# Per-chunk buffers for the q/k high and low parts, with the store and row-load order on the sync queue rearranged

A Trainium2 kernel in raw Bass, reviewed for correctness before it was run.

## The reference

~~~python
import numpy as np
import jax
import jax.numpy as jnp
def _softmax(x, axis=-1):
    return jax.nn.softmax(x, axis=axis)
def _gelu(x):
    return jax.nn.gelu(x, approximate=True)
def _silu(x):
    return jax.nn.silu(x)
def _sigmoid(x):
    return jax.nn.sigmoid(x)
def _layernorm(x, axis=-1, eps=1e-05):
    m = jnp.mean(x, axis=axis, keepdims=True)
    v = jnp.var(x, axis=axis, keepdims=True)
    return (x - m) / jnp.sqrt(v + eps)
def _scatter_add(tgt, idx, src, axis=0):
    return tgt.at[idx].add(src)
def _segment_sum(src, seg, n):
    return jax.ops.segment_sum(src, seg, n)
kernel_name = 'mk_sandwich_d1_jaxref_r8_9dc564'
def setup_inputs(seed: int=0):
    np.random.seed(seed)
    _w = jnp.asarray
    def _L0_attn_setup():
        import jax, jax.numpy as jnp
        import numpy as np
        D_MODEL = 128
        NHEAD = 16
        D_K = D_MODEL // NHEAD
        MAX_REL = 128
        key = jax.random.key(seed)
        ks = jax.random.split(key, 6)
        B, S = (4, 256)
        s = 1.0 / np.sqrt(D_MODEL)
        x = jax.random.normal(ks[0], (B, S, D_MODEL), dtype=jnp.float32)
        W_qkv = jax.random.normal(ks[1], (D_MODEL, 3 * D_MODEL), dtype=jnp.float32) * s
        b_qkv = jnp.zeros((3 * D_MODEL,), dtype=jnp.float32)
        W_out = jax.random.normal(ks[2], (D_MODEL, D_MODEL), dtype=jnp.float32) * s
        b_out = jnp.zeros((D_MODEL,), dtype=jnp.float32)
        rel_bias = jax.random.normal(ks[3], (2 * MAX_REL + 1, NHEAD), dtype=jnp.float32) * 0.02
        return {'x': x, 'W_qkv': W_qkv, 'b_qkv': b_qkv, 'W_out': W_out, 'b_out': b_out, 'rel_bias': rel_bias}
    _L0_attn_in = _L0_attn_setup()
    def _L0_ffn_setup():
        import jax, jax.numpy as jnp
        import numpy as np
        D_IN, D_HID = (128, 512)
        def _ternary(key, shape):
            return jax.random.randint(key, shape, -1, 2).astype(jnp.float32)
        def _tlin(x, w, s):
            return jnp.einsum('bsi,oi->bso', x, w) * s
        key = jax.random.key(seed)
        ks = jax.random.split(key, 12)
        inv = lambda fan: 1.0 / np.sqrt(fan).astype(np.float32)
        return {'x': jax.random.normal(ks[0], (4, 256, D_IN), dtype=jnp.float32), 'w1_w': _ternary(ks[1], (D_HID, D_IN)), 'w1_s': jax.random.uniform(ks[2], (D_HID,), dtype=jnp.float32) * inv(D_IN), 'w2_w': _ternary(ks[3], (D_HID, D_IN)), 'w2_s': jax.random.uniform(ks[4], (D_HID,), dtype=jnp.float32) * inv(D_IN), 'h1_w': _ternary(ks[5], (D_HID, D_HID)), 'h1_s': jax.random.uniform(ks[6], (D_HID,), dtype=jnp.float32) * inv(D_HID), 'h2_w': _ternary(ks[7], (D_HID, D_HID)), 'h2_s': jax.random.uniform(ks[8], (D_HID,), dtype=jnp.float32) * inv(D_HID), 'w3_w': _ternary(ks[9], (D_IN, D_HID)), 'w3_s': jax.random.uniform(ks[10], (D_IN,), dtype=jnp.float32) * inv(D_HID)}
    _L0_ffn_in = _L0_ffn_setup()
    _d = {'L0_attn_x': _L0_attn_in['x'], 'L0_attn_W_qkv': _L0_attn_in['W_qkv'], 'L0_attn_b_qkv': _L0_attn_in['b_qkv'], 'L0_attn_W_out': _L0_attn_in['W_out'], 'L0_attn_b_out': _L0_attn_in['b_out'], 'L0_attn_rel_bias': _L0_attn_in['rel_bias'], 'L0_ffn_w1_w': _L0_ffn_in['w1_w'], 'L0_ffn_w1_s': _L0_ffn_in['w1_s'], 'L0_ffn_w2_w': _L0_ffn_in['w2_w'], 'L0_ffn_w2_s': _L0_ffn_in['w2_s'], 'L0_ffn_h1_w': _L0_ffn_in['h1_w'], 'L0_ffn_h1_s': _L0_ffn_in['h1_s'], 'L0_ffn_h2_w': _L0_ffn_in['h2_w'], 'L0_ffn_h2_s': _L0_ffn_in['h2_s'], 'L0_ffn_w3_w': _L0_ffn_in['w3_w'], 'L0_ffn_w3_s': _L0_ffn_in['w3_s']}
    _x0 = _d['L0_attn_x']
    _d['L0_attn_x'] = jax.random.normal(jax.random.fold_in(jax.random.key(seed), 1), (8, 256, 128), dtype=_x0.dtype)
    del _x0
    return _d
def reference(L0_attn_x, L0_attn_W_qkv, L0_attn_b_qkv, L0_attn_W_out, L0_attn_b_out, L0_attn_rel_bias, L0_ffn_w1_w, L0_ffn_w1_s, L0_ffn_w2_w, L0_ffn_w2_s, L0_ffn_h1_w, L0_ffn_h1_s, L0_ffn_h2_w, L0_ffn_h2_s, L0_ffn_w3_w, L0_ffn_w3_s):
    def _L0_attn_ref(x, W_qkv, b_qkv, W_out, b_out, rel_bias):
        import jax, jax.numpy as jnp
        import numpy as np
        D_MODEL = 128
        NHEAD = 16
        D_K = D_MODEL // NHEAD
        MAX_REL = 128
        B, S, D = x.shape
        qkv = x @ W_qkv + b_qkv
        qkv = qkv.reshape(B, S, 3, NHEAD, D_K)
        q, k, v = (qkv[:, :, 0], qkv[:, :, 1], qkv[:, :, 2])
        scores = jnp.einsum('bihd,bjhd->bhij', q, k) / jnp.sqrt(jnp.float32(D_K))
        idxs = jnp.arange(S)
        rel = jnp.clip(idxs[:, None] - idxs[None, :] + MAX_REL, 0, 2 * MAX_REL)
        bias = rel_bias[rel]
        scores = scores + jnp.transpose(bias, (2, 0, 1))[None]
        attn = jax.nn.softmax(scores, axis=-1)
        out = jnp.einsum('bhij,bjhd->bihd', attn, v).reshape(B, S, D)
        return out @ W_out + b_out
    def _L0_ffn_ref(x, w1_w, w1_s, w2_w, w2_s, h1_w, h1_s, h2_w, h2_s, w3_w, w3_s):
        import jax, jax.numpy as jnp
        import numpy as np
        D_IN, D_HID = (128, 512)
        def _ternary(key, shape):
            return jax.random.randint(key, shape, -1, 2).astype(jnp.float32)
        def _tlin(x, w, s):
            return jnp.einsum('bsi,oi->bso', x, w) * s
        h = jax.nn.silu(_tlin(x, w1_w, w1_s)) * _tlin(x, w2_w, w2_s)
        h = jax.nn.gelu(_tlin(h, h1_w, h1_s), approximate=False)
        h = jax.nn.gelu(_tlin(h, h2_w, h2_s), approximate=False)
        return _tlin(h, w3_w, w3_s)
    x = L0_attn_x
    x = x + _layernorm(_L0_attn_ref(_layernorm(x, axis=-1), L0_attn_W_qkv, L0_attn_b_qkv, L0_attn_W_out, L0_attn_b_out, L0_attn_rel_bias), axis=-1)
    x = x + _layernorm(_L0_ffn_ref(_layernorm(x, axis=-1), L0_ffn_w1_w, L0_ffn_w1_s, L0_ffn_w2_w, L0_ffn_w2_s, L0_ffn_h1_w, L0_ffn_h1_s, L0_ffn_h2_w, L0_ffn_h2_s, L0_ffn_w3_w, L0_ffn_w3_s), axis=-1)
    return x
_drawn_inputs = setup_inputs
def setup_inputs(seed=0):
    import zlib
    import numpy as np
    out = dict(_drawn_inputs(seed))
    spreads = {'L0_attn_b_qkv': (0.0, 0.1), 'L0_attn_b_out': (0.0, 0.1)}
    factors = {'L0_attn_rel_bias': 7.081}
    for name, (base, spread) in spreads.items():
        noise = np.random.default_rng([zlib.crc32(name.encode()), seed]).standard_normal(out[name].shape)
        drawn = base * np.exp(spread * noise) if base else spread * noise
        out[name] = jnp.asarray(drawn.astype(out[name].dtype))
    for name, factor in factors.items():
        out[name] = (out[name] * factor).astype(out[name].dtype)
    return out
~~~

## The kernel before

This version passed the check below.

Parts that the change does not touch are left out, as marked.

~~~python
import concourse.bass as bass
from concourse import mybir
from contextlib import ExitStack
F32 = mybir.dt.float32
F32R = mybir.dt.float32r
I32 = mybir.dt.int32
AX = mybir.AxisListType
ALU = mybir.AluOpType
ACT = mybir.ActivationFunctionType
B, S, D = 8, 256, 128
H, DK = 16, 8
HID = 512
P = 128
EPS = 1e-5
TOK = B * S
NT = TOK // P
TPB = S // P
MAX_REL = 128
REL = 2 * MAX_REL + 1
WIN = P + S
EXT = WIN + P - 1
CH = 512
NCH = TOK // CH
TPC = CH // P
NK = HID // P
PAIRS = H // 2
GROUPS = H // 4
HALF = H // 2
PARTS = 4
KROWS = PARTS * DK
VC = DK + 1
PADS = 128
PRING = 4
W1, W2, W_H1, W_H2, W3 = 0, HID, 2 * HID, 2 * HID + NK * HID, 2 * HID + 2 * NK * HID
WCOLS = W3 + NK * D
WPIECE = 512
def windows(ap, start, step, count, width):
    return bass.AP(tensor=ap.tensor, offset=ap.offset + start, ap=[list(ap.ap[0]), [step, count], [1, width]])
def reverse(ap):
    n = ap.shape[-1]
    return bass.AP(tensor=ap.tensor, offset=ap.offset + n - 1, ap=[list(ap.ap[0]), [-1, n]])
def reverse_rows(ap):
    (row, m), (_, n) = ap.ap[1], ap.ap[2]
    return bass.AP(tensor=ap.tensor, offset=ap.offset + n - 1, ap=[list(ap.ap[0]), [row, m], [-1, n]])
def twice(ap):
    return bass.AP(tensor=ap.tensor, offset=ap.offset, ap=[list(ap.ap[0]), [0, 2], list(ap.ap[1])])
def build(nc, x, wq, wk, wv, bq, bk, bv, wo, bo, ext, ext_max, w1, s1, w2, s2, h1, h1s, h2, h2s, w3, w3s,
          ident_in, out):
    ctx = ExitStack()
    with ctx:
        def sb(name, shape, dt=F32):
            return ctx.enter_context(nc.sbuf_tensor(name, shape, dt))
        def sem(name):
            return ctx.enter_context(nc.semaphore(name))
        ident = sb("ident", [P, P])
        identr = sb("identr", [P, P], F32R)
        wq_sb = sb("wq_sb", [P, D])
        wk_sb = sb("wk_sb", [P, D])
        wv_sb = sb("wv_sb", [P, D])
        wo_sb = sb("wo_sb", [P, D])
        bq_sb = sb("bq_sb", [P, 2])
        bv_bc = sb("bv_bc", [P, D])
        bo_bc = sb("bo_bc", [P, D])
        xs = sb("xs", [P, NT, D])
        stats = sb("stats", [P, TPC, 6])
        mv = sb("mv", [P, NT, 2])
        rstd = sb("rstd", [P, NT])
        mhalf = sb("mhalf", [P, TPC])
        xn = sb("xn", [P, TPC, D])
        xT = sb("xT", [P, CH])
        z_parts = sb("z_parts", [P, 2, TOK], F32R)
        qk_hi = z_parts[:, 0, :].rearrange("p (a i n) -> p a i n", a=2, i=2)
        qk_lo = z_parts[:, 1, :].rearrange("p (a i n) -> p a i n", a=2, i=2)
        room = sb("room", [P, 2 * NK * (TOK + CH)], F32R)
        table = room[:, 0:2 * H * WIN].rearrange("p (a h c) -> p a h c", a=2, h=H)
        rows_at = 2 * H * WIN
        q_rows = room[:, rows_at:rows_at + 2 * HALF * S].rearrange(
            "p (a h n) -> p a h n", a=2, h=HALF)
        k_rows = room[:, rows_at + 2 * HALF * S:rows_at + 4 * HALF * S].rearrange(
            "p (a h n) -> p a h n", a=2, h=HALF)
        g_parts = room[:, 0:2 * NK * TOK].rearrange("p (a k n) -> p a k n", a=2, k=NK)
        a1_parts = room[:, 2 * NK * TOK:2 * NK * (TOK + CH)].rearrange("p (a k n) -> p a k n", a=2, k=NK)
        vx = sb("vx", [P, NT, H, VC])
        v_near = sb("v_near", [P, 2, TPB, H, VC])
        big = sb("big", [P, NK * TOK])
        bias_max = big[:, 0:H * WIN].rearrange("p (h c) -> p h c", h=H)
        pad = sb("pad", [P, PADS])
        mx = sb("mx", [P, TPB, H])
        mrow = sb("mrow", [HALF, 2, S], F32R)
        ring = sb("ring", [P, PRING * 4 * S])
        probs = ring[:, :].rearrange("p (a k j n) -> p a k j n", a=PRING, k=2, j=2)
        bias_raw = ring[:, 0:2 * 4 * WIN].rearrange("p (a h c) -> p a h c", a=2, h=4)
        oT = big[:, H * WIN:H * WIN + 2 * GROUPS * S].rearrange(
            "p (a g n) -> p a g n", a=2, g=GROUPS)
        qk_f = big[:, H * WIN:H * WIN + 4 * CH].rearrange("p (a i n) -> p a i n", a=2, i=2)
        rsum = sb("rsum", [P, H])
        on = sb("on", [P, TPB, D])
        onT = sb("onT", [P, S])
        y_and_z = sb("y_and_z", [P, 2 * TPB * D])
        y = y_and_z[:, 0:TPB * D].rearrange("p (t d) -> p t d", t=TPB)
        z = y_and_z[:, TPB * D:2 * TPB * D].rearrange("p (t d) -> p t d", t=TPB)
        w_hi = sb("w_hi", [P, WCOLS], F32R)
        w_lo = big[:, 0:WCOLS]
        w_low_max = sb("w_low_max", [P, WCOLS // WPIECE])
        w_low_top = sb("w_low_top", [P, 1])
        w_low_any = sb("w_low_any", [1, 1])
        hs = sb("hs", [P, 4, NK])
        w3s_sb = sb("w3s_sb", [P, 1])
        act_f = ring[:, 0:2 * NK * CH].rearrange("p (a k n) -> p a k n", a=2, k=NK)
        gate = sb("gate", [P, 2, CH])
        y3T = y_and_z[:, 0:CH]
        x_norm = (xn, y_and_z[:, :].rearrange("p (t d) -> p t d", t=TPC))
        st = [ctx.enter_context(nc.psum_tensor(f"st{i}", [P, 2, 2 * S], F32)) for i in range(2)]
        ms = [ctx.enter_context(nc.psum_tensor(f"ms{i}", [P, 2, S], F32)) for i in range(2)]
        pv = ctx.enter_context(nc.psum_tensor("pv", [P, 512], F32))
        misc = ctx.enter_context(nc.psum_tensor("misc", [P, 512], F32))
        bank = [st[0][:, 0, :], st[0][:, 1, :], st[1][:, 0, :], st[1][:, 1, :],
                ms[0][:, :, :].rearrange("p a n -> p (a n)"), ms[1][:, :, :].rearrange("p a n -> p (a n)"),
                pv[:, :], misc[:, :]]
        TBANK, QBANK, KBANK = (0, 4), (1, 5), (2, 7)
        HBANK = ((0, 1, 2, 3), (4, 5, 6, 3))
        q_dram = nc.dram_tensor("q_parts", (2, P, TOK), F32, kind="Internal").ap()
        k_dram = nc.dram_tensor("k_parts", (3, P, TOK), F32, kind="Internal").ap()
        x_in = [sem(f"x_in{c}") for c in range(NCH)]
        qkv_w_in = sem("qkv_w_in")
        out_w_in = sem("out_w_in")
        max_bias_in = sem("max_bias_in")
        raw_in = [sem(f"raw_in{i}") for i in range(2)]
        scales_in = sem("scales_in")
        ffn_w_in = [sem(f"ffn_w_in{i}") for i in range(5)]
        const_set = sem("const_set")
        psum_zeroed = sem("psum_zeroed")
        bq_scaled = sem("bq_scaled")
        identr_set = sem("identr_set")
        ones_set = sem("ones_set")
        table_hi_set = sem("table_hi_set")
        table_lo_set = sem("table_lo_set")
        dve_order = sem("dve_order")
        var_set = sem("var_set")
        rstd_set = sem("rstd_set")
        xn_set = sem("xn_set")
        xnT_ready = sem("xnT_ready")
        xT_set = sem("xT_set")
        q_ready = sem("q_ready")
        k_ready = sem("k_ready")
        v_ready = sem("v_ready")
        qk_f_set = sem("qk_f_set")
        qk_hi_set = sem("qk_hi_set")
        qk_lo_set = sem("qk_lo_set")
        v_set = sem("v_set")
        parts_out = [sem(f"parts_out{i}") for i in range(2)]
        rows_in = [[sem(f"rows_in{i}{p}") for p in range(2)] for i in range(2)]
        mrow_in = [sem(f"mrow_in{i}") for i in range(2)]
# ... lines 154 to 182 left out
        gate_set = sem("gate_set")
        g_hi_set = sem("g_hi_set")
        g_lo_pool = sem("g_lo_pool")
        g_lo_dve = sem("g_lo_dve")
        a1_ready = sem("a1_ready")
        a1_set = sem("a1_set")
        a1_hi_set = sem("a1_hi_set")
        a1_lo_set = sem("a1_lo_set")
        a2_ready = sem("a2_ready")
        a2_set = sem("a2_set")
        a2_hi_set = sem("a2_hi_set")
        a2_lo_set = sem("a2_lo_set")
        y3_ready = sem("y3_ready")
        y3T_set = sem("y3T_set")
        y3_back = sem("y3_back")
        y3_set = sem("y3_set")
        y3_norm = sem("y3_norm")
        out_set = sem("out_set")
        out_done = sem("out_done")
        block = ctx.enter_context(nc.Block())
        def layer_parts(c, i, k):
            if i == 0:
                return a1_parts[:, 0, k, :], a1_parts[:, 1, k, :]
            tok = bass.ds(c * CH, CH)
            return g_parts[:, 0, k, tok], g_parts[:, 1, k, tok]
        ROW_DMAS = PARTS
        PARTS_OUT = 5 * 16
        def load_table(eng, g):
            eng.dma_start(bias_raw[:, g % 2, :, :],
                          bass.AP(tensor=ext.tensor, offset=4 * g * EXT,
                                  ap=[[1, P], [EXT, 4], [1, WIN]])).then_inc(raw_in[g % 2], 16)
        scale = float(1.0 / DK ** 0.5)
        def matrix_of(piece):
            return sum(piece * WPIECE >= at for at in (W2, W_H1, W_H2, W3))
        WPIECES = WCOLS // WPIECE
        PIECES_AT = ((), (0, 1), (), (2,), (3, 4), (5,), (6, 7), (8, 9, 10))
        @block.sync
        def _(sp):
            xv = x.rearrange("(t p) d -> p t d", p=P)
            for c, (dst, src) in enumerate(((ident, ident_in), (wq_sb, wq), (wk_sb, wk), (wv_sb, wv))):
                sp.dma_start(xs[:, c * TPC:(c + 1) * TPC, :], xv[:, c * TPC:(c + 1) * TPC, :]).then_inc(x_in[c], 16)
                sp.dma_start(dst[:, :], src).then_inc(qkv_w_in, 16)
            for g in range(2):
                sp.wait_ge(raw_in[g], 16)
            sp.dma_start(bias_max[:, :, :], bass.AP(tensor=ext_max.tensor, offset=0,
                                                    ap=[[1, P], [EXT, H], [1, WIN]])).then_inc(max_bias_in, 16)
            def store_parts(c):
                par, tok = c % 2, slice(c * CH, (c + 1) * CH)
                sp.wait_ge(qk_hi_set, c * 2 + 2)
                sp.dma_start(q_dram[0, :, tok], qk_hi[:, par, 0, :].bitcast(F32)).then_inc(parts_out[par], 16)
                for plane in (0, 2):
                    sp.dma_start(k_dram[plane, :, tok], qk_hi[:, par, 1, :].bitcast(F32)).then_inc(parts_out[par], 16)
                sp.wait_ge(qk_lo_set, c * 2 + 2)
                sp.dma_start(q_dram[1, :, tok], qk_lo[:, par, 0, :].bitcast(F32)).then_inc(parts_out[par], 16)
                sp.dma_start(k_dram[1, :, tok], qk_lo[:, par, 1, :].bitcast(F32)).then_inc(parts_out[par], 16)
            def load_rows(b, par, half):
                for c in range(0, PARTS, 2):
                    r = 2 * 32 * half + DK * c
                    for rows, dram, part in ((q_rows, q_dram, 0), (k_rows, k_dram, c // 2)):
                        src = bass.AP(tensor=dram.tensor, offset=(part * P + half * HALF) * TOK + b * S,
                                      ap=[[H * TOK, 2 * DK], [TOK, HALF], [1, S]])
                        sp.dma_start(rows[r:r + 2 * DK, par, :, :].bitcast(F32), src).then_inc(rows_in[half][par], 16)
            store_parts(0)
            sp.wait_ge(parts_out[0], PARTS_OUT)
            for half in range(2):
                load_rows(0, 0, half)
            for g in (2, 3):
                sp.wait_ge(table_lo_set, g - 1)
                load_table(sp, g)
                if g == 2:
                    store_parts(1)
                    for half in range(2):
                        load_rows(1, 1, half)
            store_parts(2)
            store_parts(3)
            for par in range(2):
                sp.wait_ge(parts_out[par], NCH // 2 * PARTS_OUT)
            def load_mrow(b, par, half):
                sp.wait_ge(mrow_set, b * 2 + 1 + half)
                r = 64 * half + KROWS
                sp.dma_start(q_rows[r:r + 1, par, :, :].bitcast(F32), mrow[:, half, :].bitcast(F32)).then_inc(mrow_in[half], 16)
            load_mrow(0, 0, 0)
            def batch(b, par, more=True, ahead=True):
                load_mrow(b, par, 1)
                if ahead:
                    sp.wait_ge(st_ready, b * PAIRS + PAIRS // 2)
                    load_rows(b + 2, par, 0)
                if more:
                    load_mrow(b + 1, 1 - par, 0)
                if ahead:
                    sp.wait_ge(st_ready, b * PAIRS + PAIRS)
                    load_rows(b + 2, par, 1)
            with sp.Fori(0, (B - 2) // 2) as i:
                batch(i * 2, 0)
                batch(i * 2 + 1, 1)
            batch(B - 2, 0, ahead=False)
            batch(B - 1, 1, more=False, ahead=False)
            ov = out.rearrange("(t p) d -> p t d", p=P)
            for i, (dst, src) in enumerate(((hs[:, 0, :], s1), (hs[:, 1, :], s2), (hs[:, 2, :], h1s), (hs[:, 3, :], h2s),
                                              (w3s_sb[:, :], w3s))):
                sp.dma_start(dst, src).then_inc(scales_in, 16)
            sp.wait_ge(ms_read, B * 2 * PAIRS)
            for i, (at, src) in enumerate(((W1, w1), (W2, w2), (W_H1, h1), (W_H2, h2), (W3, w3))):
                sp.dma_start(w_lo[:, at:at + src.shape[-1]], src).then_inc(ffn_w_in[i], 16)
            with sp.Fori(0, NCH) as c:
                sp.wait_ge(out_set, c + 1)
                sp.dma_start(ov[:, bass.ds(c * TPC, TPC), :], xs[:, bass.ds(c * TPC, TPC), :]).then_inc(out_done, 16)
            sp.wait_ge(out_done, NCH * 16)
        @block.gpsimd
        def _(pool):
            nc.gpsimd.memset(mhalf[:, :], -0.5).then_inc(const_set, 1)
            pool.wait_ge(const_set, 1)
            def inv_std(n, width, at=0):
                pool.wait_ge(var_set, n)
                nc.gpsimd.tensor_tensor(rstd[:, at:at + width], mv[:, at:at + width, 1], mhalf[:, 0:width],
                                        ALU.pow).then_inc(rstd_set, 1)
            for c in range(NCH):
                inv_std(c + 1, TPC, c * TPC)
                if c == 0:
                    nc.gpsimd.memset(vx[:, :, :, DK:VC], 1.0).then_inc(const_set, 1)
            pool.wait_ge(rstd_set, NCH)
            nc.gpsimd.memset(k_rows[KROWS:KROWS + 1, :, :, :].bitcast(F32), 1.0).then_inc(ones_set, 1)
            pool.wait_ge(ones_set, 1)
            r = 64 + KROWS
            nc.gpsimd.memset(k_rows[r:r + 1, :, :, :].bitcast(F32), 1.0).then_inc(ones_set, 1)
            pool.wait_ge(ones_set, 2)
            for g in range(GROUPS):
                pool.wait_ge(table_hi_set, g + 1)
                nc.gpsimd.tensor_tensor(table[:, 1, 4 * g:4 * g + 4, :], reverse_rows(bias_raw[:, g % 2, :, :]),
                                        table[:, 0, 4 * g:4 * g + 4, :].bitcast(F32),
                                        ALU.subtract).then_inc(table_lo_set, 1)
            pool.wait_ge(v_set, NCH)
            def keep_near(b, par):
# ... lines 316 to 330 left out
            with pool.Fori(0, NCH) as c:
                for k in range(0, NK, 2):
                    pool.wait_ge(g_hi_set, c * NK + (k + 1))
                    tok = bass.ds(c * CH, CH)
                    nc.gpsimd.tensor_tensor(g_parts[:, 1, k, tok], act_f[:, 0, k, :],
                                            g_parts[:, 0, k, tok].bitcast(F32), ALU.subtract).then_inc(g_lo_pool, 1)
            with pool.Fori(0, NCH) as c:
                inv_std(c + NCH + 2 * B + 1, TPC)
        @block.vector
        def _(dve):
            nc.vector.memset(pv[:, :], 0.0).then_inc(psum_zeroed, 1)
            held = [0]
            def hold(semaphore, value):
                dve.wait_ge(semaphore, value)
                if not isinstance(value, int):
                    held[0] += 1
                    nc.vector.memset(pad[0:1, held[0] % PADS:held[0] % PADS + 1], 0.0)
            def moments(src, tiles, base, at=0):
                for t in range(tiles):
                    last = nc.vector.bn_stats(stats[:, t, :], src(t))
                last.then_inc(dve_order, 1)
                hold(dve_order, base + 1)
                for t in range(tiles):
                    last = nc.vector.bn_aggr(mv[:, at + t, :], stats[:, t, :])
                last.then_inc(dve_order, 1)
                dve.wait_ge(dve_order, base + 2)
                var = mv[:, at:at + tiles, 1]
                nc.vector.tensor_scalar(var, var, EPS, None, ALU.add).then_inc(var_set, 1)
            def normalize(dst, src, t, at=0):
                return nc.vector.tensor_scalar(dst, src, mv[:, at + t, 0:1], rstd[:, at + t:at + t + 1],
                                               ALU.subtract, ALU.mult)
            def x_moments(c):
                dve.wait_ge(x_in[c], 16)
                moments(lambda t: xs[:, c * TPC + t, :], TPC, c * 2, c * TPC)
            def x_normalize(c):
                dve.wait_ge(rstd_set, c + 1)
                if c >= 2:
                    dve.wait_ge(xnT_ready, c - 1)
                for t in range(TPC):
                    last = normalize(x_norm[c % 2][:, t, :], xs[:, c * TPC + t, :], t, c * TPC)
                last.then_inc(xn_set, 1)
            x_moments(0)
            x_moments(1)
            x_normalize(0)
            x_moments(2)
            x_normalize(1)
            dve.wait_ge(qkv_w_in, 112)
            nc.vector.tensor_scalar(bq_sb[:, 0:1], bq_sb[:, 0:1], scale, None, ALU.mult).then_inc(bq_scaled, 1)
            x_moments(3)
            nc.vector.tensor_copy(identr[:, :], ident[:, :]).then_inc(identr_set, 1)
            for c in range(NCH):
                if c + 2 < NCH:
                    x_normalize(c + 2)
                dve.wait_ge(v_ready, c + 1)
                dve.wait_ge(const_set, 2)
                nc.vector.tensor_tensor(
                    vx[:, c * TPC:(c + 1) * TPC, :, 0:DK],
                    bank[3].rearrange("p (t h d) -> p t h d", t=TPC, h=H),
                    bv_bc[:, :].rearrange("p (o h d) -> p o h d", o=1, h=H).broadcast_to((P, TPC, H, DK)),
                    ALU.add).then_inc(v_set, 1)
                if c >= 2:
                    dve.wait_ge(parts_out[c % 2], PARTS_OUT)
                for i in range(2):
                    dve.wait_ge(qk_hi_set, c * 2 + (i + 1))
                    nc.vector.tensor_tensor(qk_lo[:, c % 2, i, :], qk_f[:, c % 2, i, :],
                                            qk_hi[:, c % 2, i, :].bitcast(F32), ALU.subtract).then_inc(qk_lo_set, 1)
            dve.wait_ge(max_bias_in, 16)
            def maxima(b, s):
                for it in range(TPB):
                    hold(ms_ready, b * (2 * PAIRS) + (2 * s + it + 1))
                    for k in range(2):
                        h = 2 * s + k
                        col = P - it * P
                        last = nc.vector.tensor_tensor_reduce(
                            out=ms[it][:, k, :], in0=ms[it][:, k, :], in1=reverse(bias_max[:, h, WIN - S - col:WIN - col]), scale=1.0,
                            scalar=-3.4e38, op0=ALU.add, op1=ALU.max, accum_out=mx[:, it, h:h + 1])
                    last.then_inc(ms_read, 1)
            base = 2 * NCH
            def weigh(b, it):
                dve.wait_ge(o_ready, b * TPB + it + 1)
                heads = misc[:, :].rearrange("p (h c) -> p h c", h=H)
                n = b * 6 + base + 1 + it
                nc.vector.reciprocal(rsum[:, :], heads[:, :, DK]).then_inc(dve_order, 1)
                dve.wait_ge(dve_order, n)
                nc.vector.tensor_tensor(
                    on[:, it, :].rearrange("p (h d) -> p h d", h=H), heads[:, :, 0:DK],
                    rsum[:, :].rearrange("p (h o) -> p h o", o=1).broadcast_to((P, H, DK)),
                    ALU.mult).then_inc(on_set, 1)
            dve.wait_ge(out_w_in, 32)
            def attn_moments(b):
                dve.wait_ge(y_ready, b + 1)
                nc.vector.tensor_tensor(y[:, :, :], misc[:, 0:TPB * D].rearrange("p (t d) -> p t d", t=TPB),
                                        bo_bc[:, :].rearrange("p (o d) -> p o d", o=1).broadcast_to((P, TPB, D)),
                                        ALU.add).then_inc(y_read, 1)
                hold(y_read, b + 1)
                moments(lambda t: y[:, t, :], TPB, b * 6 + base + 2)
            def residual(b, tile):
                dve.wait_ge(rstd_set, b * 2 + NCH + 1)
                for t in range(TPB):
                    last = normalize(y[:, t, :], y[:, t, :], t)
                last.then_inc(y_norm, 1)
                dve.wait_ge(y_norm, b + 1)
                xb = xs[:, bass.ds(b * TPB, TPB), :] if not isinstance(b, int) else xs[:, TPB * b:TPB * b + TPB, :]
                nc.vector.tensor_tensor(xb, xb, y[:, :, :], ALU.add).then_inc(x1_set, 1)
                hold(x1_set, b + 1)
                moments(lambda t: xs[:, bass.ds(b * TPB + t, 1), :].rearrange("p o d -> p (o d)"), TPB,
                        b * 6 + base + 4)
            def second_norm(b):
                dve.wait_ge(rstd_set, b * 2 + NCH + 2)
                if not (isinstance(b, int) and b == 0):
                    dve.wait_ge(zT_ready, b)
                for t in range(TPB):
                    last = normalize(z[:, t, :], xs[:, bass.ds(b * TPB + t, 1), :].rearrange("p o d -> p (o d)"), t)
                last.then_inc(z_set, 1)
            def z_low(b):
                dve.wait_ge(z_hi_set, b + 1)
                tok = bass.ds(b * S, S)
                nc.vector.tensor_tensor(z_parts[:, 1, tok], misc[:, 0:S], z_parts[:, 0, tok].bitcast(F32),
                                        ALU.subtract).then_inc(z_lo_set, 1)
            def weights_low(piece):
                cols = slice(piece * WPIECE, (piece + 1) * WPIECE)
                dve.wait_ge(w_hi_set, piece + 1)
                nc.vector.tensor_tensor(w_lo[:, cols], w_lo[:, cols], w_hi[:, cols].bitcast(F32),
                                        ALU.subtract).then_inc(w_lo_set, 1)
                dve.wait_ge(w_lo_set, piece + 1)
                nc.vector.tensor_reduce(w_low_max[:, piece:piece + 1], w_lo[:, cols], AX.X, ALU.max,
                                        apply_absolute_value=True).then_inc(w_low_max_set, 1)
            for s in range(PAIRS):
# ... lines 459 to 482 left out
            dve.wait_ge(w_low_max_set, WPIECES)
            nc.vector.tensor_reduce(w_low_top[:, :], w_low_max[:, :], AX.X, ALU.max).then_inc(w_low_top_set, 1)
            weigh(B - 1, 0)
            weigh(B - 1, 1)
# ... lines 487 to 490 left out
            dve.wait_ge(w_low_row, 1)
            nc.vector.tensor_reduce(w_low_any[:, :], bank[0][0:1, 0:P], AX.X, ALU.max).then_inc(w_low_any_set, 1)
            dve.wait_ge(scales_in, 80)
            def gates(c, first=False):
                def low(k):
                    dve.wait_ge(g_hi_set, c * NK + (k + 1))
                    tok = bass.ds(c * CH, CH)
                    nc.vector.tensor_tensor(g_parts[:, 1, k, tok], act_f[:, 0, k, :],
                                            g_parts[:, 0, k, tok].bitcast(F32), ALU.subtract).then_inc(g_lo_dve, 1)
                for k in range(NK):
                    dve.wait_ge(silu_done, c * NK + (k + 1))
                    if not first:
                        if k % 2 == 0:
                            dve.wait_ge(g_lo_pool, c * (NK // 2) + (k // 2 - NK // 2 + 1))
                        else:
                            hold(g_lo_dve, c * (NK // 2) + (k // 2 - NK // 2 + 1))
                    nc.vector.scalar_tensor_tensor(
                        out=act_f[:, 0, k, :], in0=bank[2 * k + 1], scalar=hs[:, 1, k:k + 1],
                        in1=gate[:, k % 2, :], op0=ALU.mult, op1=ALU.mult).then_inc(gate_set, 1)
# ... lines 510 to 516 left out
            def layer_low(c, i):
                for k in range(NK):
                    dve.wait_ge((a1_hi_set, a2_hi_set)[i], c * NK + (k + 1))
                    hi, lo = layer_parts(c, i, k)
                    nc.vector.tensor_tensor(lo, act_f[:, i, k, :], hi.bitcast(F32),
                                            ALU.subtract).then_inc((a1_lo_set, a2_lo_set)[i], 1)
            def last_norm(c):
                dve.wait_ge(y3_set, c + 1)
                moments(lambda t: xn[:, t, :], TPC, c * 2 + base3)
                dve.wait_ge(rstd_set, c + (NCH + 2 * B + 1))
                for t in range(TPC):
                    last = normalize(xn[:, t, :], xn[:, t, :], t)
                last.then_inc(y3_norm, 1)
                dve.wait_ge(y3_norm, c + 1)
                xc = xs[:, bass.ds(c * TPC, TPC), :]
                nc.vector.tensor_tensor(xc, xc, xn[:, :, :], ALU.add).then_inc(out_set, 1)
            layer_low(0, 0)
            layer_low(0, 1)
            with dve.Fori(1, NCH) as c:
                layer_low(c, 0)
                layer_low(c, 1)
                last_norm(c - 1)
            last_norm(NCH - 1)
        @block.scalar
        def _(act):
            for dst, src in ((bq_sb[:, 0:1], bq), (bq_sb[:, 1:2], bk), (bv_bc, bv.broadcast_to((P, D)))):
                act.dma_start(dst[:, :], src).then_inc(qkv_w_in, 16)
            for dst, src in ((wo_sb, wo), (bo_bc, bo.broadcast_to((P, D)))):
                act.dma_start(dst[:, :], src).then_inc(out_w_in, 16)
            act.wait_ge(qkv_w_in, 112)
            for g in range(2):
                load_table(act, g)
            def keep_xT(c):
                act.wait_ge(xnT_ready, c + 1)
                if c > 0:
                    act.wait_ge(v_ready, c)
                nc.scalar.copy(xT[:, :], bank[TBANK[c % 2]]).then_inc(xT_set, 1)
            def table_high(g):
                act.wait_ge(raw_in[g % 2], 16 * (g // 2 + 1))
                nc.scalar.copy(table[:, 0, 4 * g:4 * g + 4, :], reverse_rows(bias_raw[:, g % 2, :, :])).then_inc(table_hi_set, 1)
            keep_xT(0)
            act.wait_ge(bq_scaled, 1)
            for c in range(NCH):
                if c >= 2:
                    act.wait_ge(qk_lo_set, (c - 1) * 2)
                for i, (ready, banks) in enumerate(((q_ready, QBANK), (k_ready, KBANK))):
                    act.wait_ge(ready, c + 1)
                    nc.scalar.activation(qk_f[:, c % 2, i, :], bank[banks[c % 2]], ACT.Identity,
                                         bias=bq_sb[:, i:i + 1], scale=scale if i == 0 else 1.0).then_inc(qk_f_set, 1)
                if c + 1 < NCH:
                    keep_xT(c + 1)
                if c >= 2:
                    act.wait_ge(parts_out[c % 2], PARTS_OUT)
                for i in range(2):
                    act.wait_ge(qk_f_set, c * 2 + (i + 1))
                    nc.scalar.copy(qk_hi[:, c % 2, i, :], qk_f[:, c % 2, i, :]).then_inc(qk_hi_set, 1)
                if c < 2:
                    table_high(c)
            for g in (2, 3):
                table_high(g)
            def minus_max(b, half):
                act.wait_ge(mT_ready, b * 2 + 1 + half)
                if not (isinstance(b, int) and b == 0):
                    act.wait_ge(mrow_in[half], b * 16)
                nc.scalar.mul(mrow[:, half, :], misc[0:HALF, 0:S], -1.0).then_inc(mrow_set, 1)
            def probabilities(b, s, first=False):
                act.wait_ge(st_ready, b * PAIRS + (s + 1))
                if not (first and s < PRING):
                    act.wait_ge(pv_ready, b * GROUPS + ((s - PRING) // 2 + 1))
                nc.scalar.activation(probs[:, s % PRING, :, :, :].rearrange("p k j n -> p (k j n)"),
                                     st[s % 2][:, :, :].rearrange("p k n -> p (k n)"), ACT.Exp).then_inc(exp_done, 1)
            def keep_weighted(b, par, g):
                act.wait_ge(pv_ready, b * GROUPS + (g + 1))
                nc.scalar.copy(oT[:, par, g, :], pv[:, 0:S]).then_inc(oT_set, 1)
            def keep_onT(b):
                act.wait_ge(onT_ready, b + 1)
                nc.scalar.copy(onT[:, :], misc[:, 0:S]).then_inc(onT_set, 1)
            def keep_zT(b):
                act.wait_ge(zT_ready, b + 1)
                nc.scalar.copy(z_parts[:, 0, bass.ds(b * S, S)], misc[:, 0:S]).then_inc(z_hi_set, 1)
            def weights_high(piece):
                act.wait_ge(ffn_w_in[matrix_of(piece)], 16)
                cols = slice(piece * WPIECE, (piece + 1) * WPIECE)
                nc.scalar.copy(w_hi[:, cols], w_lo[:, cols]).then_inc(w_hi_set, 1)
            minus_max(0, 0)
            act.wait_ge(table_lo_set, GROUPS)
            def batch(b, par, first=False, more=True):
                for s in range(PAIRS):
                    if s == 1:
                        minus_max(b, 1)
                    if s == 4 and not first:
                        keep_onT(b - 1)
                    if s == 6 and more:
                        minus_max(b + 1, 0)
                    if not more:
                        for piece in PIECES_AT[s]:
                            weights_high(piece)
                    if s == 7 and not first:
                        keep_zT(b - 1)
                    probabilities(b, s, first)
                    if s == 0 and not first:
                        keep_weighted(b - 1, 1 - par, GROUPS - 1)
                    if s >= 2 and s % 2 == 0:
# ... lines 620 to 629 left out
            def gates(c, first=False):
                def high(k):
                    act.wait_ge(gate_set, c * NK + (k + 1))
                    nc.scalar.copy(g_parts[:, 0, k, bass.ds(c * CH, CH)], act_f[:, 0, k, :]).then_inc(g_hi_set, 1)
                for k in range(NK):
                    act.wait_ge(up_ready, c * NK + (k + 1))
# ... lines 636 to 645 left out
            def layer(c, i, first=False):
                ready, done, hi_set, lo_set = ((a1_ready, a1_set, a1_hi_set, a1_lo_set),
                                               (a2_ready, a2_set, a2_hi_set, a2_lo_set))[i]
                for k in range(NK):
# ... lines 650 to 654 left out
                    act.wait_ge(done, c * NK + (k + 1))
                    nc.scalar.copy(layer_parts(c, i, k)[0], act_f[:, i, k, :]).then_inc(hi_set, 1)
            def keep_y3T(c):
                act.wait_ge(y3_ready, c + 1)
                nc.scalar.mul(y3T[:, :], bank[7], w3s_sb[:, 0:1]).then_inc(y3T_set, 1)
            def keep_y3(c, first=False):
                act.wait_ge(y3_back, c + 1)
                if not first:
                    act.wait_ge(out_set, c)
                nc.scalar.copy(xn[:, :, :].rearrange("p t d -> p (t d)"), bank[7]).then_inc(y3_set, 1)
            act.wait_ge(g_lo_pool, NCH * NK // 2)
            act.wait_ge(g_lo_dve, NCH * NK // 2)
# ... lines 667 to 680 left out
        def _(pe):
# ... lines 682 to 709 left out
            def max_scores(b, par, s, first=False):
                if s % (PAIRS // 2) == 0:
                    pe.wait_ge(rows_in[s // (PAIRS // 2)][par], b * (ROW_DMAS * 8) + ROW_DMAS * (16 - 8 * par))
                for it in range(TPB):
# ... lines 714 to 719 left out
                    last.then_inc(ms_ready, 1)
            def maxima_T(b, half):
                pe.wait_ge(ms_read, b * (2 * PAIRS) + PAIRS * (half + 1))
                for it in range(TPB):
                    last = mm(misc[0:HALF, it * P:(it + 1) * P], mx[:, it, half * HALF:(half + 1) * HALF],
                              ident[:, :], start=True, stop=True)
                last.then_inc(mT_ready, 1)
# ... lines 727 to 844 left out
            def product(o, weight, x, exact, first=True, last=True):
                hi, lo = x
                w = w_hi[:, weight]
                mm(o, w, hi, start=first, stop=False)
                done = mm(o, w, lo, start=False, stop=last and exact)
# ... lines 850 to 853 left out
            def columns(at, j, k, width):
                return slice(at + j * width + k * P, at + j * width + (k + 1) * P)
            def gates(c, exact, first=False):
                zc = [z_parts[:, a, bass.ds(c * CH, CH)] for a in range(2)]
                for k in range(NK):
                    if not first:
# ... lines 860 to 929 left out
def kernel(**inputs):
# ... lines 931 to 956 left out
    args = [nc.dram_tensor(k, v.shape, mybir.dt.from_np(v.dtype), kind="ExternalInput").ap() for k, v in arrays.items()]
    out = nc.dram_tensor("out", (TOK, D), F32, kind="ExternalOutput").ap()
# ... lines 959 to 962 left out
~~~

## The change

The high and low parts of q and k used to share a two-deep ring inside `z_parts`, so ScalarE and VectorE had to wait at chunks 2 and 3 for the DRAM stores of chunks 0 and 1. The change gives each of the four chunks its own region: two in `z_parts` and two in `w_hi`, which stays idle until the FFN weights are split. The waits on `parts_out` in both compute engines then go away. The sync queue issues its stores earlier, loads the rows of batch 1 after them, and checks all remaining stores with one wait.

~~~diff
--- before.py
+++ after.py
@@ -68,10 +68,13 @@
         mhalf = sb("mhalf", [P, TPC])
         xn = sb("xn", [P, TPC, D])
         xT = sb("xT", [P, CH])
         z_parts = sb("z_parts", [P, 2, TOK], F32R)
-        qk_hi = z_parts[:, 0, :].rearrange("p (a i n) -> p a i n", a=2, i=2)
-        qk_lo = z_parts[:, 1, :].rearrange("p (a i n) -> p a i n", a=2, i=2)
+        w_hi = sb("w_hi", [P, WCOLS], F32R)
+        qk_parts = [view[:, 2 * CH * n:2 * CH * (n + 2)].rearrange("p (a i n) -> p a i n", a=2, i=2)
+                    for view in (z_parts[:, :, :].rearrange("p a n -> p (a n)"), w_hi) for n in (0, 2)]
+        qk_hi = [parts[:, 0, :, :] for parts in qk_parts]
+        qk_lo = [parts[:, 1, :, :] for parts in qk_parts]
         room = sb("room", [P, 2 * NK * (TOK + CH)], F32R)
         table = room[:, 0:2 * H * WIN].rearrange("p (a h c) -> p a h c", a=2, h=H)
         rows_at = 2 * H * WIN
         q_rows = room[:, rows_at:rows_at + 2 * HALF * S].rearrange(
@@ -98,9 +101,8 @@
         onT = sb("onT", [P, S])
         y_and_z = sb("y_and_z", [P, 2 * TPB * D])
         y = y_and_z[:, 0:TPB * D].rearrange("p (t d) -> p t d", t=TPB)
         z = y_and_z[:, TPB * D:2 * TPB * D].rearrange("p (t d) -> p t d", t=TPB)
-        w_hi = sb("w_hi", [P, WCOLS], F32R)
         w_lo = big[:, 0:WCOLS]
         w_low_max = sb("w_low_max", [P, WCOLS // WPIECE])
         w_low_top = sb("w_low_top", [P, 1])
         w_low_any = sb("w_low_any", [1, 1])
@@ -226,16 +228,16 @@
                 sp.wait_ge(raw_in[g], 16)
             sp.dma_start(bias_max[:, :, :], bass.AP(tensor=ext_max.tensor, offset=0,
                                                     ap=[[1, P], [EXT, H], [1, WIN]])).then_inc(max_bias_in, 16)
             def store_parts(c):
-                par, tok = c % 2, slice(c * CH, (c + 1) * CH)
+                tok = slice(c * CH, (c + 1) * CH)
                 sp.wait_ge(qk_hi_set, c * 2 + 2)
-                sp.dma_start(q_dram[0, :, tok], qk_hi[:, par, 0, :].bitcast(F32)).then_inc(parts_out[par], 16)
+                sp.dma_start(q_dram[0, :, tok], qk_hi[c][:, 0, :].bitcast(F32)).then_inc(parts_out[c > 0], 16)
                 for plane in (0, 2):
-                    sp.dma_start(k_dram[plane, :, tok], qk_hi[:, par, 1, :].bitcast(F32)).then_inc(parts_out[par], 16)
+                    sp.dma_start(k_dram[plane, :, tok], qk_hi[c][:, 1, :].bitcast(F32)).then_inc(parts_out[c > 0], 16)
                 sp.wait_ge(qk_lo_set, c * 2 + 2)
-                sp.dma_start(q_dram[1, :, tok], qk_lo[:, par, 0, :].bitcast(F32)).then_inc(parts_out[par], 16)
-                sp.dma_start(k_dram[1, :, tok], qk_lo[:, par, 1, :].bitcast(F32)).then_inc(parts_out[par], 16)
+                sp.dma_start(q_dram[1, :, tok], qk_lo[c][:, 0, :].bitcast(F32)).then_inc(parts_out[c > 0], 16)
+                sp.dma_start(k_dram[1, :, tok], qk_lo[c][:, 1, :].bitcast(F32)).then_inc(parts_out[c > 0], 16)
             def load_rows(b, par, half):
                 for c in range(0, PARTS, 2):
                     r = 2 * 32 * half + DK * c
                     for rows, dram, part in ((q_rows, q_dram, 0), (k_rows, k_dram, c // 2)):
@@ -250,14 +252,13 @@
                 sp.wait_ge(table_lo_set, g - 1)
                 load_table(sp, g)
                 if g == 2:
                     store_parts(1)
-                    for half in range(2):
-                        load_rows(1, 1, half)
-            store_parts(2)
+                    store_parts(2)
             store_parts(3)
-            for par in range(2):
-                sp.wait_ge(parts_out[par], NCH // 2 * PARTS_OUT)
+            for half in range(2):
+                load_rows(1, 1, half)
+            sp.wait_ge(parts_out[1], (NCH - 1) * PARTS_OUT)
             def load_mrow(b, par, half):
                 sp.wait_ge(mrow_set, b * 2 + 1 + half)
                 r = 64 * half + KROWS
                 sp.dma_start(q_rows[r:r + 1, par, :, :].bitcast(F32), mrow[:, half, :].bitcast(F32)).then_inc(mrow_in[half], 16)
@@ -387,14 +388,12 @@
                     vx[:, c * TPC:(c + 1) * TPC, :, 0:DK],
                     bank[3].rearrange("p (t h d) -> p t h d", t=TPC, h=H),
                     bv_bc[:, :].rearrange("p (o h d) -> p o h d", o=1, h=H).broadcast_to((P, TPC, H, DK)),
                     ALU.add).then_inc(v_set, 1)
-                if c >= 2:
-                    dve.wait_ge(parts_out[c % 2], PARTS_OUT)
                 for i in range(2):
                     dve.wait_ge(qk_hi_set, c * 2 + (i + 1))
-                    nc.vector.tensor_tensor(qk_lo[:, c % 2, i, :], qk_f[:, c % 2, i, :],
-                                            qk_hi[:, c % 2, i, :].bitcast(F32), ALU.subtract).then_inc(qk_lo_set, 1)
+                    nc.vector.tensor_tensor(qk_lo[c][:, i, :], qk_f[:, c % 2, i, :],
+                                            qk_hi[c][:, i, :].bitcast(F32), ALU.subtract).then_inc(qk_lo_set, 1)
             dve.wait_ge(max_bias_in, 16)
             def maxima(b, s):
                 for it in range(TPB):
                     hold(ms_ready, b * (2 * PAIRS) + (2 * s + it + 1))
@@ -564,13 +563,11 @@
                     nc.scalar.activation(qk_f[:, c % 2, i, :], bank[banks[c % 2]], ACT.Identity,
                                          bias=bq_sb[:, i:i + 1], scale=scale if i == 0 else 1.0).then_inc(qk_f_set, 1)
                 if c + 1 < NCH:
                     keep_xT(c + 1)
-                if c >= 2:
-                    act.wait_ge(parts_out[c % 2], PARTS_OUT)
                 for i in range(2):
                     act.wait_ge(qk_f_set, c * 2 + (i + 1))
-                    nc.scalar.copy(qk_hi[:, c % 2, i, :], qk_f[:, c % 2, i, :]).then_inc(qk_hi_set, 1)
+                    nc.scalar.copy(qk_hi[c][:, i, :], qk_f[:, c % 2, i, :]).then_inc(qk_hi_set, 1)
                 if c < 2:
                     table_high(c)
             for g in (2, 3):
                 table_high(g)
~~~

## The check

The check is the build for the chip, then a run in the instruction-level simulator with its race detector on. The run must end, and the outputs must be finite and agree with the reference within bounds. The ways it can end:

A. it passes
B. a data race: two accesses to the same memory (SBUF, PSUM or DRAM) that nothing orders, a PSUM bank conflict among them
C. a semaphore race: a wait that different increments can meet, or an increment or clear that is not ordered with a wait and can change what the wait sees
D. deadlock or hang: instructions wait on each other for ever, whether the build finds the cycle, the simulator stops, or the run times out
E. NaN or inf turns up in an output or on the way
F. wrong values: finite, but they differ from the reference by more than the check allows
G. a read of memory that was never written or still holds another tile's data, or an access out of bounds
H. the build refuses the kernel: no space, an operand or instruction that the hardware rules do not allow, or a check of the builder such as low-precision accumulation
I. the chip stops the program with an error

## The review, before the run

**Index arithmetic.** `z_parts` flattens to 2·2048 = 4096 columns. The slices `2 * CH * n:2 * CH * (n + 2)` give 0:2048 and 2048:4096 for n = 0 and 2. `w_hi` has WCOLS = 512 + 512 + 2048 + 2048 + 512 = 5632 columns, so 0:4096 fits. Each 2048-column slice splits into (a=2, i=2, n=512). The list order gives chunks 0 and 1 to `z_parts` and chunks 2 and 3 to `w_hi`, with no overlap. Every use shown now has the form `qk_hi[c][:, i, :]` or `qk_lo[c][:, i, :]`.

**Build.** `w_hi` is only declared earlier and nothing new is allocated. The tensors shown sum to about 209,000 bytes per partition, as before. Both homes are F32R, so output dtypes and the `bitcast(F32)` reads are unchanged.

**Semaphore counts.** `parts_out[c > 0]` sends chunk 0 to index 0: 5 DMAs × 16 = 80, equal to `PARTS_OUT`. Chunks 1 to 3 go to index 1: 240, equal to `(NCH - 1) * PARTS_OUT`. Each wait needs every increment its semaphore ever gets, so no partial mix of DMAs can satisfy it.

**Rows read from DRAM.** Batch 1 covers tokens 256 to 511, inside chunk 0. `sp.wait_ge(parts_out[0], PARTS_OUT)` therefore still covers `load_rows(1, 1, half)`. Stores of chunks 1 to 3 may be in flight beside it, but they touch tokens 512 and up. Batches 2 and later load after the 240 wait. The `rows_in` counts are unchanged: four DMAs, 64 per load.

**Removed waits.** They protected ring reuse at c−2, and no region is reused within this phase now. `qk_f` still has two slots, guarded by `act.wait_ge(qk_lo_set, (c - 1) * 2)`.

At c = 3 the removed waits also implied `table_lo_set` ≥ 1, and so the ones rows. That ordering survives elsewhere. The sync engine waits for `table_lo_set` 1 and 2 before `load_mrow(0, 0, 0)`, and ScalarE waits for `GROUPS` before its first batch.

**Reuse of `z_parts` and `w_hi`.** This place deserves the least trust. `keep_zT` and `z_low` overwrite `z_parts`; `weights_high` overwrites `w_hi`.
- The sync engine passes the 80 and 240 waits before it issues any `load_mrow`.
- ScalarE waits on `mrow_in[half]` in `minus_max` for b > 0, before `keep_zT(0)` in batch 1 and `weights_high` in the last batch.
- `z_low` follows through `z_hi_set`.
- VectorE's low writes and high reads of chunks 2 and 3 are ordered by `qk_lo_set`, which `store_parts` waits on before the same chain.
- The 11 pieces of 512 rewrite all 5632 columns of `w_hi` before the FFN, so no q/k remains are left for the matmuls.

**Deadlock.** The new sync order is store 0, rows 0, table 2, stores 1 and 2, table 3, store 3, rows 1.
- Store 2 needs `qk_hi_set` and `qk_lo_set` at 6. ScalarE reaches that after `table_high(0)` and `table_high(1)`, whose loads it issued itself.
- `table_lo_set` ≥ 2 needs only those two groups.
- Store 3 needs counts of 8: ScalarE issues its high copies before it enters `table_high(2)`, and VectorE's subtractions wait for nothing from there.
- `table_high(2)` and `table_high(3)` need loads already issued by the sync engine without waiting on them.
- The first maxima need only the rows of batch 0, so the later load of batch 1 closes no cycle.

**PSUM.** Bank use is untouched. The removed edges ran from DMA completion to ScalarE and VectorE, so no PE bank guard could rest on them except through the table chain, which remains.

**Numerics.** The values and operations are the same; only their place changes.

The residual risk is an unseen use of the old `qk_hi` layout or of `parts_out` in the lines left out.

Chances: A 93%, B 3%, C 1%, D 1%, E 0.3%, F 0.7%, G 0.3%, H 0.5%, I 0.2%.

Forecast: A.

## The result

The version passed the check.

## Why

The change removes two waits from the compute engines and gives each of the four chunks of q/k parts a place of its own. It holds because no place is used twice while a DRAM store still reads it, and because one later wait covers all the remaining stores.

**No region is shared between chunks.** Each slice `2 * CH * n:2 * CH * (n + 2)` is 2048 columns wide, and n is 0 or 2. In the flattened `z_parts` (4096 columns) and in `w_hi` (5632 columns) this gives 0:2048 and 2048:4096. Chunks 0 and 1 sit in `z_parts`, chunks 2 and 3 in `w_hi`. With n in (0, 1) the second slice would start at 1024 and lie over the low part of the chunk before it. That write could meet a store in flight, and the removed waits, which reached back two chunks, would not have covered it.

**`qk_f` still has two slots.** The wait `act.wait_ge(qk_lo_set, (c - 1) * 2)` stays. It keeps ScalarE from overwriting a slot that VectorE still reads. Had it gone with the others, nothing printed would keep chunk 2 from overwriting the source of chunk 0's subtraction.

**The counts match.** Each `store_parts` call issues five DMAs of 16, which is 80. Chunk 0 alone raises `parts_out[0]`, and chunks 1 to 3 raise `parts_out[1]` to 240. The waits ask for `PARTS_OUT` and `(NCH - 1) * PARTS_OUT`, the full totals, so no mixture of partly finished DMAs can meet them. Had the stores kept `parts_out[par]`, index 1 would have stopped at 160 and the sync engine would have waited for ever.

**The rows of batch 1 are in DRAM.** They are tokens 256 to 511 and belong to chunk 0, whose 80 is awaited before `load_rows(0, 0, half)`. The loads of batches 2 and later come after the wait for 240. Moving any of those ahead of that wait could read DRAM that a store is still writing.

**The later owners come after the stores.** The sync engine passes the wait for 240 before its first `load_mrow`. ScalarE's `minus_max` for b = 1 waits on `mrow_in[half]`, and only later does `keep_zT(0)` write `z_parts`. VectorE's `z_low` follows through `z_hi_set`. For `w_hi` there is a direct edge: `weights_high` waits on `ffn_w_in`, raised by DMAs that the sync engine issues after the same wait for 240. Without that wait, the path through `mrow_in` would not by itself show that the stores of chunks 1 to 3 had finished reading.

**The new order closes no cycle.** Of the table groups, store 2 and the load of table 3 need only 0 and 1, which ScalarE loads itself. ScalarE produces the high parts of chunk 3 before `table_high(2)`. The sync engine issues the loads of tables 2 and 3 without waiting for those copies.

The pass agrees with these orders but does not single out which of them is necessary; no run with a wait left out is shown. Whether the earlier stores save time is not run.

## On a chip

A simulator pass leaves open the speed and the behaviour of the DMAs on a chip, where the order of completion is not FIFO per issuing engine, as the Trainium skill states under "DMA: Bandwidth & Descriptors". The code waits only for full totals on `parts_out`, so an early increment of one DMA cannot stand in for another that has not landed, but no chip run is shown.

## The review in hindsight

The forecast was right. The deciding step was to ask what else the removed waits had protected: the review found that ring reuse was gone, checked that `qk_f` kept its own guard, and then followed the later owners of `z_parts` and `w_hi` back to the sync engine's waits for 80 and 240. Its counts of 80 and 240 also ruled out a wait on `parts_out` that could not be met.

For `w_hi` it used the chain through `mrow_in`. A shorter proof was in the printed code: `act.wait_ge(ffn_w_in[matrix_of(piece)], 16)` depends on DMAs that the sync engine issues after the wait for 240. This is a longer route to the same result, not an error.

The doubt it kept about uses in the omitted lines was fair, and the pass shows that no such use made the check fail.

## What to carry to other kernels

When a ring becomes one buffer per chunk and its waits are removed, list everything those waits ordered, including the next owner of the borrowed memory, and find the edge that still covers each. When DMAs are regrouped over semaphores, recount every increment and wait for the full total, since the Trainium skill under "DMA: Bandwidth & Descriptors" says an intermediate value does not tell which bytes have landed. When issue order changes on one queue, walk it against the engines that feed it, to see that no wait depends on something issued later on the same queue.
